# Reordering of the first group's start-up work in layer 0: constant-row loads, their semaphore totals, and the splitting of w2 on ScalarE and VectorE

A Trainium2 kernel in raw Bass, reviewed for correctness before it was run.

## The reference

~~~python
import numpy as np
import jax
import jax.numpy as jnp
def _softmax(x, axis=-1):
    return jax.nn.softmax(x, axis=axis)
def _gelu(x):
    return jax.nn.gelu(x, approximate=True)
def _silu(x):
    return jax.nn.silu(x)
def _sigmoid(x):
    return jax.nn.sigmoid(x)
def _layernorm(x, axis=-1, eps=1e-05):
    m = jnp.mean(x, axis=axis, keepdims=True)
    v = jnp.var(x, axis=axis, keepdims=True)
    return (x - m) / jnp.sqrt(v + eps)
def _scatter_add(tgt, idx, src, axis=0):
    return tgt.at[idx].add(src)
def _segment_sum(src, seg, n):
    return jax.ops.segment_sum(src, seg, n)
kernel_name = 'mk_adj_resnorm_d2_adj_r2_d7da6c'
def setup_inputs(seed: int=0):
    np.random.seed(seed)
    _w = jnp.asarray
    def _rec_inputs():
        import jax
        import jax.numpy as jnp
        _gk = jax.random.key(seed)
        x = -0.0001538 + 1 * jax.random.normal(jax.random.fold_in(_gk, 1), (128, 64, 384), jnp.float32)
        _a = jax.random.bernoulli(jax.random.fold_in(_gk, 2), 0.0625, (128, 64, 64))
        _a = jnp.logical_or(_a, jnp.swapaxes(_a, -1, -2))
        _a = jnp.logical_or(_a, jnp.eye(64, dtype=bool))
        _af = _a.astype(jnp.float32)
        _af = _af * jax.random.uniform(jax.random.fold_in(_gk, 3), (128, 64, 64), jnp.float32, 0.05, 5.06092)
        adj = _af
        return (x, adj)
    x, adj = _rec_inputs()
    def _L0_gnn_setup():
        import jax, jax.numpy as jnp
        import numpy as np
        D_MODEL = 384
        NHEADS = 8
        D_FF = 1536
        B, N = (8, 512)
        EPS = 1e-06
        def _rmsnorm(x, alpha, gamma):
            x = x * jax.lax.rsqrt(jnp.mean(x * x, axis=-1, keepdims=True) + EPS)
            return alpha * x + gamma
        key = jax.random.key(seed)
        ks = jax.random.split(key, 10)
        d, f = (D_MODEL, D_FF)
        s = 1.0 / np.sqrt(d)
        inp = {'x': jax.random.normal(ks[0], (B, N, d), dtype=jnp.float32), 'attn_bias': jax.random.normal(ks[1], (B, N, N), dtype=jnp.float32), 'wq': jax.random.normal(ks[2], (d, d), dtype=jnp.float32) * s, 'bq': jnp.zeros((d,), jnp.float32), 'wk': jax.random.normal(ks[3], (d, d), dtype=jnp.float32) * s, 'bk': jnp.zeros((d,), jnp.float32), 'wv': jax.random.normal(ks[4], (d, d), dtype=jnp.float32) * s, 'bv': jnp.zeros((d,), jnp.float32), 'wo': jax.random.normal(ks[5], (d, d), dtype=jnp.float32) * s, 'bo': jnp.zeros((d,), jnp.float32), 'w1': jax.random.normal(ks[6], (d, f), dtype=jnp.float32) * s, 'b1': jnp.zeros((f,), jnp.float32), 'w2': jax.random.normal(ks[7], (f, d), dtype=jnp.float32) * (1.0 / np.sqrt(f)), 'b2': jnp.zeros((d,), jnp.float32), 'alpha1': jnp.ones((d,), jnp.float32), 'gamma1': jnp.ones((d,), jnp.float32), 'alpha2': jnp.ones((d,), jnp.float32), 'gamma2': jnp.ones((d,), jnp.float32)}
        return inp
    _L0_gnn_all = _L0_gnn_setup()
    _L0_gnn_in = {k: v for k, v in _L0_gnn_all.items() if k in ('wq', 'bq', 'wk', 'bk', 'wv', 'bv', 'wo', 'bo', 'w1', 'b1', 'w2', 'b2', 'alpha1', 'gamma1', 'alpha2', 'gamma2')}
    del _L0_gnn_all
    def _L1_gnn_setup():
        import jax, jax.numpy as jnp
        import numpy as np
        NUM_HEADS = 12
        HIDDEN = 384
        HEAD = HIDDEN // NUM_HEADS
        B, N = (16, 256)
        key = jax.random.key(seed)
        ks = jax.random.split(key, 9)
        s = 0.02
        return {'x': jax.random.normal(ks[0], (B, N, HIDDEN), jnp.float32), 'spatial_encoding': jax.random.normal(ks[1], (B, N, N), jnp.float32), 'edge_encoding': jax.random.normal(ks[2], (B, N, N), jnp.float32), 'Wq': jax.random.normal(ks[3], (HIDDEN, HIDDEN), jnp.float32) * s, 'Wk': jax.random.normal(ks[4], (HIDDEN, HIDDEN), jnp.float32) * s, 'Wv': jax.random.normal(ks[5], (HIDDEN, HIDDEN), jnp.float32) * s, 'bv': jax.random.normal(ks[6], (HIDDEN,), jnp.float32) * s, 'Wo': jax.random.normal(ks[7], (HIDDEN, HIDDEN), jnp.float32) * s, 'bo': jax.random.normal(ks[8], (HIDDEN,), jnp.float32) * s}
    _L1_gnn_all = _L1_gnn_setup()
    _L1_gnn_in = {k: v for k, v in _L1_gnn_all.items() if k in ('Wq', 'Wk', 'Wv', 'bv', 'Wo', 'bo')}
    del _L1_gnn_all
    return {'x': x, 'adj': adj, 'L0_gnn_wq': _L0_gnn_in['wq'], 'L0_gnn_bq': _L0_gnn_in['bq'], 'L0_gnn_wk': _L0_gnn_in['wk'], 'L0_gnn_bk': _L0_gnn_in['bk'], 'L0_gnn_wv': _L0_gnn_in['wv'], 'L0_gnn_bv': _L0_gnn_in['bv'], 'L0_gnn_wo': _L0_gnn_in['wo'], 'L0_gnn_bo': _L0_gnn_in['bo'], 'L0_gnn_w1': _L0_gnn_in['w1'], 'L0_gnn_b1': _L0_gnn_in['b1'], 'L0_gnn_w2': _L0_gnn_in['w2'], 'L0_gnn_b2': _L0_gnn_in['b2'], 'L0_gnn_alpha1': _L0_gnn_in['alpha1'], 'L0_gnn_gamma1': _L0_gnn_in['gamma1'], 'L0_gnn_alpha2': _L0_gnn_in['alpha2'], 'L0_gnn_gamma2': _L0_gnn_in['gamma2'], 'L1_gnn_Wq': _L1_gnn_in['Wq'], 'L1_gnn_Wk': _L1_gnn_in['Wk'], 'L1_gnn_Wv': _L1_gnn_in['Wv'], 'L1_gnn_bv': _L1_gnn_in['bv'], 'L1_gnn_Wo': _L1_gnn_in['Wo'], 'L1_gnn_bo': _L1_gnn_in['bo']}
def reference(x, adj, L0_gnn_wq, L0_gnn_bq, L0_gnn_wk, L0_gnn_bk, L0_gnn_wv, L0_gnn_bv, L0_gnn_wo, L0_gnn_bo, L0_gnn_w1, L0_gnn_b1, L0_gnn_w2, L0_gnn_b2, L0_gnn_alpha1, L0_gnn_gamma1, L0_gnn_alpha2, L0_gnn_gamma2, L1_gnn_Wq, L1_gnn_Wk, L1_gnn_Wv, L1_gnn_bv, L1_gnn_Wo, L1_gnn_bo):
    import jax
    import jax.numpy as jnp
    def _L0_gnn_ref(x, attn_bias, wq, bq, wk, bk, wv, bv, wo, bo, w1, b1, w2, b2, alpha1, gamma1, alpha2, gamma2):
        import jax, jax.numpy as jnp
        import numpy as np
        D_MODEL = 384
        NHEADS = 8
        D_FF = 1536
        B, N = (8, 512)
        EPS = 1e-06
        def _rmsnorm(x, alpha, gamma):
            x = x * jax.lax.rsqrt(jnp.mean(x * x, axis=-1, keepdims=True) + EPS)
            return alpha * x + gamma
        b, n, d = x.shape
        h = NHEADS
        dh = d // h
        scaling = dh ** (-0.5)
        def split_heads(t):
            return t.reshape(b, n, h, dh).transpose(0, 2, 1, 3)
        q = split_heads(x @ wq + bq)
        k = split_heads(x @ wk + bk)
        v = split_heads(x @ wv + bv)
        scores = jnp.einsum('bhqd,bhkd->bhqk', q, k) * scaling
        scores = scores + attn_bias[:, None, :, :]
        attn = jax.nn.softmax(scores, axis=-1)
        ctx = jnp.einsum('bhij,bhjd->bhid', attn, v)
        ctx = ctx.transpose(0, 2, 1, 3).reshape(b, n, d)
        attn_out = ctx @ wo + bo
        x = _rmsnorm(x + attn_out, alpha1, gamma1)
        ff = jax.nn.silu(x @ w1 + b1) @ w2 + b2
        x = _rmsnorm(x + ff, alpha2, gamma2)
        return x
    def _L1_gnn_ref(x, spatial_encoding, edge_encoding, Wq, Wk, Wv, bv, Wo, bo):
        import jax, jax.numpy as jnp
        import numpy as np
        NUM_HEADS = 12
        HIDDEN = 384
        HEAD = HIDDEN // NUM_HEADS
        B, N = (16, 256)
        b, n, h = x.shape
        scale = jnp.asarray(HIDDEN, x.dtype) ** (-0.5)
        q = (x @ Wq.T).reshape(b, n, NUM_HEADS, HEAD)
        k = (x @ Wk.T).reshape(b, n, NUM_HEADS, HEAD)
        v = (x @ Wv.T + bv).reshape(b, n, NUM_HEADS, HEAD)
        bias = (spatial_encoding + edge_encoding)[:, None]
        scores = jnp.einsum('bqhd,bkhd->bhqk', q, k) * scale + bias
        row_nonzero = jnp.any(scores != 0, axis=-1, keepdims=True)
        scores = jnp.where(row_nonzero, scores, -jnp.inf)
        p = jax.nn.softmax(scores, axis=-1)
        p = jnp.nan_to_num(p)
        out = jnp.einsum('bhqk,bkhd->bqhd', p, v).reshape(b, n, h)
        return out @ Wo.T + bo
    x = _layernorm(x + _L0_gnn_ref(x, adj, L0_gnn_wq, L0_gnn_bq, L0_gnn_wk, L0_gnn_bk, L0_gnn_wv, L0_gnn_bv, L0_gnn_wo, L0_gnn_bo, L0_gnn_w1, L0_gnn_b1, L0_gnn_w2, L0_gnn_b2, L0_gnn_alpha1, L0_gnn_gamma1, L0_gnn_alpha2, L0_gnn_gamma2), axis=-1)
    x = _layernorm(x + _L1_gnn_ref(x, adj, adj, L1_gnn_Wq, L1_gnn_Wk, L1_gnn_Wv, L1_gnn_bv, L1_gnn_Wo, L1_gnn_bo), axis=-1)
    return x
_drawn_inputs = setup_inputs
def setup_inputs(seed=0):
    import zlib
    import numpy as np
    out = dict(_drawn_inputs(seed))
    spreads = {'L0_gnn_bq': (0.0, 0.642),
     'L0_gnn_bk': (0.0, 0.8),
     'L0_gnn_bv': (0.0, 0.1),
     'L0_gnn_bo': (0.0, 0.1),
     'L0_gnn_b1': (0.0, 0.335),
     'L0_gnn_b2': (0.0, 0.1),
     'L0_gnn_alpha1': (1.0, 0.2),
     'L0_gnn_gamma1': (1.0, 0.2),
     'L0_gnn_alpha2': (1.0, 0.2),
     'L0_gnn_gamma2': (1.0, 0.2)}
    factors = {'L1_gnn_Wq': 8.0, 'L1_gnn_Wk': 8.0, 'L1_gnn_bv': 6.316, 'L1_gnn_bo': 3.0}
    for name, (base, spread) in spreads.items():
        noise = np.random.default_rng([zlib.crc32(name.encode()), seed]).standard_normal(out[name].shape)
        drawn = base * np.exp(spread * noise) if base else spread * noise
        out[name] = jnp.asarray(drawn.astype(out[name].dtype))
    for name, factor in factors.items():
        out[name] = (out[name] * factor).astype(out[name].dtype)
    return out
~~~

## The kernel before

This version passed the check below.

Parts that the change does not touch are left out, as marked.

~~~python
from contextlib import ExitStack
import concourse.bass as bass
from concourse import mybir
F32 = mybir.dt.float32
F32R = mybir.dt.float32r
ALU = mybir.AluOpType
ACT = mybir.ActivationFunctionType
AX_X = mybir.AxisListType.X
P = 128
GRAPHS, NODES, D = 128, 64, 384
TOKENS = GRAPHS * NODES
TILES = 2
GROUP = TILES * P
GB = GROUP // NODES
NG = TOKENS // GROUP
KT = D // P
H0, H1 = 8, 12
DH0, DH1 = D // H0, D // H1
F = 1536
FC = F // P
FP = FC // 2
RING = 3
EPS_RMS, EPS_LN = 1e-6, 1e-5
ROOT = float(D) ** -0.5
SCALE0, SCALE1 = float(DH0) ** -0.5, float(D) ** -0.5
def head_blocks(heads):
    dh = D // heads
    blocks, span = [], []
    for t in range(KT):
        own = [h for h in range(heads) if h * dh < (t + 1) * P and (h + 1) * dh > t * P]
        span.append((len(blocks), len(blocks) + len(own), own[0]))
        blocks += [(t, h) for h in own]
    return blocks, span
BLOCKS0, SPAN0 = head_blocks(H0)
BLOCKS1, SPAN1 = head_blocks(H1)
NB0, NB1 = len(BLOCKS0), len(BLOCKS1)
def wait(eng, sem, value):
    if not isinstance(value, int) or value > 0:
        eng.wait_ge(sem, value)
def layer0(nc, block, sem, x, xT, adj, w, w_next, x2, shared):
    VW = DH0 + 1
    VE = H0 // 2 * VW
    with ExitStack() as ctx:
        def sb(name, shape, dt=F32):
            return ctx.enter_context(nc.sbuf_tensor(name, shape, dt))
        bank = [ctx.enter_context(nc.psum_tensor(f"a_bank{i}", [P, 512], F32)) for i in range(8)]
        A, B, ACC = bank[0:3], bank[3:6], bank[6:8]
        wide = {"wq": D, "wk": D, "wv": 2 * VE, "wo": D, "w1": F, "w2": D}
        tall = {n: FC if n == "w2" else KT for n in wide}
        W = {n: [sb(f"a_{n}_{s}", [P, tall[n], wide[n]], F32R) for s in ("hi", "lo")] for n in ("w1", "w2")}
        attn_W, ident = shared["W"], shared["ident"]
        for n in ("wq", "wk", "wv", "wo"):
            W[n] = [part[:, :, 0:wide[n]] for part in attn_W[n]]
        rows = {n: sb(f"a_{n}", [P, D]) for n in ("bo", "alpha1", "gamma1", "b2", "alpha2", "gamma2")}
        bv = sb("a_bv", [P, 2, H0 // 2, VW])
        mask = sb("a_mask", [P, NB0])
        kbias = sb("a_kbias", [P, NB0])
        bq, bk, b1 = sb("a_bq", [P, KT]), sb("a_bk", [P, KT]), sb("a_b1", [P, FC])
        half, eps_rms, eps_ln = (shared[n] for n in ("half", "eps_rms", "eps_ln"))
        sizes = [("xt_raw", KT * GROUP), ("x_bo", TILES * D), ("x_res", TILES * D),
                 ("q", KT * GROUP), ("k_blocks", GB * NB0 * NODES), ("v_nat", TILES * 2 * VE),
# ... lines 62 to 69 left out
        STAGE_AT = sum(n for name, n in sizes[:[name for name, _ in sizes].index("q")])
# ... lines 71 to 90 left out
        zsum, nmean, nmean_c = (sb(f"a_{n}", [P, TILES]) for n in ("zsum", "nmean", "nmean_c"))
        bias_loaded, const_loaded, row_set = sem("bias_loaded"), sem("const_loaded"), sem("row_set")
        xt_loaded, x_loaded, res_loaded, adj_loaded, x2_stored = (
            sem(n) for n in ("xt_loaded", "x_loaded", "res_loaded", "adj_loaded", "x2_stored"))
# ... lines 95 to 111 left out
        SLOT = KT * 2 * shared["VE1"]
        first = [(n, w[n], attn_W[n], 0, KT, wide[n], i) for i, n in enumerate(("wq", "wk", "wv", "wo"))]
        parts = {"w1": [(t, c, 512) for t in range(KT) for c in range(0, F, 512)],
                 "w2": [(t, 0, D) for t in range(FC)]}
        start = {name: sum(n for _, n in sizes[:i]) for i, (name, _) in enumerate(sizes)}
        slots = {"w1": [work[:, start[n] + i * 512:start[n] + (i + 1) * 512] for n in ("x_bo", "x1") for i in range(3)],
                 "w2": [work[:, start["silu"] + i * D:start["silu"] + (i + 1) * D] for i in range(4)]}
        third = [(n, w_next[m], attn_W[n], 0, KT, 2 * shared["VE1"] if n == "wv" else D, i)
                 for i, (n, m) in enumerate(zip(("wq", "wk", "wv", "wo"), ("Wq", "Wk", "Wv", "Wo")))]
        first_loaded = [sem(f"first_loaded{i}") for i in range(4)]
        part_loaded = {n: [sem(f"{n}_loaded{i}") for i in range(len(slots[n]))] for n in slots}
        part_hi, part_lo = ({n: sem(f"{n}_{s}_done") for n in slots} for s in ("hi", "lo"))
        third_loaded = [sem(f"third_loaded{i}") for i in range(4)]
        third_hi, third_lo, third_set = (sem(n) for n in ("third_hi", "third_lo", "third_set"))
        def stage(piece):
            return work[:, STAGE_AT + piece[6] * SLOT:STAGE_AT + piece[6] * SLOT + KT * piece[5]]
        def load_piece(sp, piece, loaded, dh):
            name, dram, _, t, k, cols, _ = piece
            src = dram.rearrange("(t p) c -> p t c", p=P)
            dst = stage(piece).rearrange("p (k c) -> p k c", k=KT)
            if name != "wv":
                sp.dma_start(dst, src).then_inc(loaded, 16)
                return
            dst = stage(piece).rearrange("p (k r h c) -> p k r h c", k=KT, r=2, c=dh + 1)
            src = src.rearrange("p k (h r d) -> p k r h d", r=2, d=dh)
            for kk in range(KT):
                for r in range(2):
                    sp.dma_start(dst[:, kk, r, :, 0:dh], src[:, kk, r]).then_inc(loaded, 16)
        def pieces_of(piece):
            return 16 * (2 * KT if piece[0] == "wv" else 1)
        def halves(piece, s):
            return piece[2][s][:, :, 0:piece[5]]
        def part(name, i, s):
            t, c, n = parts[name][i]
            return W[name][s][:, t, c:c + n]
        def staged(name, i):
            return slots[name][i % len(slots[name])][:, 0:parts[name][i][2]]
        N_BIAS = 4 + 2
        N_CONST = 3 + len(rows) + 2
        last = {}
        @block.sync
        def _(sp):
            def load_xt(g):
                wait(sp, xt_lo, g)
                for k in range(KT):
                    sp.dma_start(xt_raw[:, k * GROUP:(k + 1) * GROUP], xT[k, g]).then_inc(xt_loaded, 16)
            def load_adj(g):
                wait(sp, biased, TILES * g)
                sp.dma_start(adj_in[:], adj[g]).then_inc(adj_loaded, 16)
            def load_x(g):
                wait(sp, y1_done, TILES * g)
                sp.dma_start(x_bo, x[g]).then_inc(x_loaded, 16)
            def load_res(g):
                wait(sp, z_done, TILES * g)
                sp.dma_start(x_res, x[g]).then_inc(res_loaded, 16)
            def swap_v(g, t):
                a, b = TILES * t, TILES * t + 1
                sp.wait_ge(v_done, TILES * g + t + 1)
                sp.dma_start(v_pairs[64:P, a, VE:2 * VE], v_nat[0:64, t, VE:2 * VE]).then_inc(v_swapped[t], 16)
                sp.dma_start(v_pairs[0:64, b, 0:VE], v_nat[64:P, t, 0:VE]).then_inc(v_swapped[t], 16)
            def store(g):
                sp.wait_ge(x2_done, TILES * (g + 1))
                sp.dma_start(x2[g], z).then_inc(x2_stored, 16)
            def load_row(dst, name):
                sp.dma_start(dst[:], w[name].rearrange("(a d) -> a d", a=1).broadcast_to([P, D])).then_inc(const_loaded, 16)
            def load_bv(row, name, dh, heads, loaded):
                src = w[name].rearrange("(a h r d) -> a r h d", a=1, r=2, d=dh)
                for r in range(2):
                    sp.dma_start(row[:, r, :, 0:dh], src[:, r].broadcast_to([P, heads // 2, dh])).then_inc(loaded, 16)
            def load_consts():
                for dst, name in ((shared["mask"], "mask1"), (b1, "b1")):
                    sp.dma_start(dst[:], w[name]).then_inc(const_loaded, 16)
                for name in rows:
                    load_row(rows[name], name)
                sp.wait_ge(part_lo["w1"], len(parts["w1"]))
                load_x(0)
                load_row(shared["bo"], "bo1")
                load_bv(shared["bv"], "bv1", DH1, H1, const_loaded)
            load_xt(0)
            for i in range(2):
                load_piece(sp, first[i], first_loaded[i], DH0)
            for dst, name in ((bq, "bq"), (bk, "bk"), (mask, "mask0"), (ident, "ident")):
                sp.dma_start(dst[:], w[name]).then_inc(bias_loaded, 16)
            sp.wait_ge(stage_set, 1)
            load_piece(sp, first[2], first_loaded[2], DH0)
            sp.wait_ge(row_set, 1)
            load_bv(bv, "bv", DH0, H0, bias_loaded)
            load_piece(sp, first[3], first_loaded[3], DH0)
            load_adj(0)
            def load_parts(name, which):
                for i in which:
                    t, c, n = parts[name][i]
                    if i >= len(slots[name]):
                        sp.wait_ge(part_lo[name], i - len(slots[name]) + 1)
                    sp.dma_start(staged(name, i), w[name][t * P:(t + 1) * P, c:c + n]).then_inc(
                        part_loaded[name][i % len(slots[name])], 16)
            def load_third():
                sp.wait_ge(third_set, 1)
                for i, piece in enumerate(third):
                    load_piece(sp, piece, third_loaded[i], DH1)
            def step(g, att=True, ffn=True, late=True, more=True):
                if att:
                    if more:
                        load_xt(g + 1)
                    if not ffn:
                        load_parts("w1", range(0, 6))
                        load_parts("w2", range(0, 2))
                        sp.wait_ge(pairs_zeroed, 1)
                    for t in range(TILES):
                        swap_v(g, t)
                    if not ffn:
                        load_parts("w2", range(2, 4))
                        load_parts("w1", range(6, 9))
                        load_consts()
                        load_parts("w2", range(4, FC))
                    if more:
                        load_adj(g + 1)
                elif ffn:
                    load_third()
                if late:
# ... lines 232 to 234 left out
                if att and more:
                    load_x(g + 1)
            step(0, ffn=False, late=False)
            step(1, late=False)
# ... lines 239 to 244 left out
        def _(pe):
# ... lines 246 to 249 left out
            def qk(g):
                wait(pe, xt_lo, g + 1)
                for u in range(3):
                    if isinstance(g, int) and g == 0:
                        pe.wait_ge(w_lo, 1 if u == 0 else 2)
                    if isinstance(g, int) and g == 1:
                        pe.wait_ge(*((q_done, u + 1) if u < 2 else (k_done, 1)))
                    elif not isinstance(g, int) or g > 1:
                        pe.wait_ge(silu_done, FP * (g - 1) - 2 + u)
                    for s in range(2):
# ... lines 260 to 296 left out
            def turn_p(g, t):
                if isinstance(g, int) and g == 0:
                    pe.wait_ge(bias_loaded, 16 * N_BIAS)
                pe.wait_ge(exp_done, TILES * g + t + 1)
                if t == 0:
# ... lines 302 to 342 left out
            def ffn1(f, p, att):
                if isinstance(f, int) and f == 0 and p == 0:
                    pe.wait_ge(part_lo["w1"], len(parts["w1"]))
                if p == 0:
                    pe.wait_ge(x1t_lo, TILES * (f + 1))
# ... lines 348 to 351 left out
                for s in range(2):
                    m = 2 * p + s
                    for k in range(KT):
                        r = mm3(A[p % 3][:, s * GROUP:(s + 1) * GROUP],
                                [W["w1"][j][:, k, m * P:(m + 1) * P] for j in range(2)],
                                [x1_t[j][:, k, :] for j in range(2)], k == 0, k == KT - 1)
                r.then_inc(f1_mm, 1)
            def ffn2(f, p):
                pe.wait_ge(hid_lo, FP * f + p + 1)
                if p == 0:
                    wait(pe, y2_done, TILES * f)
                    if isinstance(f, int) and f == 0:
                        pe.wait_ge(part_lo["w2"], FC)
                for s in range(2):
                    for t in range(TILES):
                        c = s * GROUP + t * P
                        r = mm3(ACC[t][:, 0:D], [hid[j][:, p % RING, c:c + P] for j in range(2)],
                                [W["w2"][j][:, 2 * p + s, :] for j in range(2)],
                                p == 0 and s == 0, p == FP - 1 and s == 1)
                r.then_inc(f2_mm, 1)
            def step(g, att=True, ffn=True, more=True):
                f = g - 1
                if att and not (isinstance(g, int) and g == 1):
                    qk(g)
                if ffn:
# ... lines 377 to 384 left out
                if att:
                    for t in range(TILES):
                        scores(g, t, ffn)
                if att and not ffn:
                    qk(g + 1)
                if ffn:
# ... lines 391 to 423 left out
        def _(act):
            def high(piece, loaded, done):
                act.wait_ge(loaded, pieces_of(piece))
                act.activation(halves(piece, 0), stage(piece).rearrange("p (k c) -> p k c", k=KT), ACT.Copy).then_inc(done, 1)
            def part_high(name, which):
                for i in which:
                    act.wait_ge(part_loaded[name][i % len(slots[name])], 16 * (i // len(slots[name]) + 1))
                    act.activation(part(name, i, 0), staged(name, i), ACT.Copy).then_inc(part_hi[name], 1)
            def split_x(g):
# ... lines 433 to 457 left out
            def hidden(f, p):
                act.wait_ge(f1_mm, FP * f + p + 1)
                if isinstance(f, int) and f == 0 and p == 0:
                    act.wait_ge(part_lo["w2"], FC)
                wait(act, hid_lo, FP * f + p - 1)
                for s in range(2):
# ... lines 464 to 492 left out
            for i in range(1, 4):
                high(first[i], first_loaded[i], w_hi)
            act.wait_ge(bias_loaded, 16 * N_BIAS)
            act.wait_ge(kbias_set, 1)
            def step(g, att=True, ffn=True, late=True, more=True):
                f, e = g - 1, g - 2
                fresh = att and not ffn
                if att:
                    take_q(g)
# ... lines 502 to 506 left out
                if ffn:
                    hidden(f, 0)
                if fresh:
                    split_x(g + 1)
                    act.wait_ge(pairs_zeroed, 1)
                if att:
                    for t in range(TILES):
                        keep_v(g, t)
                if ffn:
                    hidden(f, 1)
                if fresh:
                    part_high("w1", range(0, 6))
                if att:
                    for t in range(TILES):
                        exp(g, t)
                if fresh:
                    part_high("w1", range(6, 9))
                if ffn:
                    hidden(f, 2)
                if att:
                    for t in range(TILES):
                        take_pt(g, t)
                if ffn:
                    for p in (3, 4):
                        if not att:
                            high(third[p - 3], third_loaded[p - 3], third_hi)
                        hidden(f, p)
                if fresh:
                    part_high("w2", range(0, 4))
                elif att and more:
                    split_x(g + 1)
                if att:
                    for t in range(TILES):
                        ctxt_high(g, t)
                elif ffn:
                    high(third[2], third_loaded[2], third_hi)
                if ffn:
                    hidden(f, 5)
                if fresh:
                    part_high("w2", range(4, 8))
                    act.wait_ge(const_loaded, 16 * N_CONST)
                if att:
                    for t in range(TILES):
                        square(x1, y1_done, ssq1, sq1_done, TILES * g + t + 1, t, ctxt[:, t, :])
                if fresh:
                    part_high("w2", range(8, FC))
                if not att and ffn:
                    high(third[3], third_loaded[3], third_hi)
                if ffn and att:
                    mean_square(f)
            step(0, ffn=False, late=False)
            step(1, late=False)
            with act.Fori(2, NG - 1) as g:
                step(g)
            step(NG - 1, more=False)
            step(NG, att=False)
            last["scalar"] = (lambda: mean_square(NG - 1), lambda: variance(NG - 1))
        @block.vector
        def _(dve):
            dve.memset(bv[:], 1.0)
            dve.memset(shared["bv"][:], 1.0).then_inc(row_set, 1)
            dve.memset(stage(first[2]), 0.0).then_inc(stage_set, 1)
            def low(piece, hi, count, done):
                dve.wait_ge(hi, count)
                dve.tensor_tensor(halves(piece, 1), stage(piece).rearrange("p (k c) -> p k c", k=KT),
                                  halves(piece, 0).bitcast(F32), ALU.subtract).then_inc(done, 1)
            def part_low(which):
                for i in which:
                    dve.wait_ge(part_hi["w2"], i + 1)
                    dve.tensor_tensor(part("w2", i, 1), staged("w2", i), part("w2", i, 0).bitcast(F32),
                                      ALU.subtract).then_inc(part_lo["w2"], 1)
            def split_x(g):
                dve.wait_ge(xt_hi, g + 1)
                dve.tensor_tensor(xt[1][:].rearrange("p k n -> p (k n)"), xt_raw,
                                  xt[0][:].bitcast(F32).rearrange("p k n -> p (k n)"), ALU.subtract).then_inc(xt_lo, 1)
            def take_k(g):
                dve.wait_ge(qk_mm, 3 * g + 3)
                wait(dve, s_mm, TILES * g)
# ... lines 585 to 606 left out
            def soften(g, t):
# ... lines 608 to 612 left out
                dve.scalar_tensor_tensor(out=s, in0=B[1 + t][:, :].rearrange("p (h n) -> p h n", h=H0), scalar=SCALE0,
                                         in1=adj_in[:, t, :].unsqueeze(1).broadcast_to([P, H0, NODES]),
                                         op0=ALU.mult, op1=ALU.add).then_inc(biased, 1)
                dve.wait_ge(biased, TILES * g + t + 1)
                dve.tensor_reduce(smax[:, t, :], s, AX_X, ALU.max).then_inc(maxed, 1)
                dve.wait_ge(maxed, TILES * g + t + 1)
                dve.tensor_tensor(s, s, smax[:, t, :].unsqueeze(2).broadcast_to([P, H0, NODES]),
                                  ALU.subtract).then_inc(shifted, 1)
            def take_ctx(g, t):
# ... lines 622 to 626 left out
                dve.tensor_tensor(ctxt[:, t, :].rearrange("p (h c) -> p h c", h=H0), o[:, :, 0:DH0],
                                  rden[:, t, :].unsqueeze(2).broadcast_to([P, H0, DH0]), ALU.mult).then_inc(ctx_done, 1)
            def ctxt_low(g, t):
                dve.wait_ge(ctxt_hi, TILES * g + t + 1)
# ... lines 631 to 639 left out
            def scale_x1(g, t):
                dve.wait_ge(rstd1_done, g + 1)
                dve.scalar_tensor_tensor(out=x1[:, t, :], in0=x1[:, t, :], scalar=rstd1[:, t:t + 1], in1=rows["alpha1"][:],
                                         op0=ALU.mult, op1=ALU.mult).then_inc(x1_scaled, 1)
            def take_y2(f, t):
# ... lines 645 to 649 left out
            def rms_norm(e):
                dve.wait_ge(rstd2_done, e + 1)
                for t in range(TILES):
                    dve.scalar_tensor_tensor(out=z[:, t, :], in0=z[:, t, :], scalar=rstd2[:, t:t + 1],
                                             in1=rows["alpha2"][:], op0=ALU.mult, op1=ALU.mult).then_inc(z_scaled, 1)
                dve.wait_ge(xres_done, e + 1)
                for t in range(TILES):
# ... lines 657 to 668 left out
            split_x(0)
            for i in range(1, 4):
                low(first[i], w_hi, i + 1, w_lo)
            dve.wait_ge(bias_loaded, 16 * N_BIAS)
            dve.wait_ge(w_lo, len(first))
            for k in range(KT):
                b0, b1_, _h = SPAN0[k]
                r = dve.tensor_scalar(kbias[:, b0:b1_], mask[:, b0:b1_], bk[:, k:k + 1], None, ALU.mult)
            r.then_inc(kbias_set, 1)
            def step(g, att=True, ffn=True, late=True, more=True):
                f, e = g - 1, g - 2
                fresh = att and not ffn
                if ffn:
                    for t in range(TILES):
                        x1t_low(f, t)
                if att:
                    take_k(g)
                    for t in range(TILES):
                        take_v(g, t)
                elif ffn:
                    dve.wait_ge(o_mm, TILES * NG)
                    dve.memset(stage(third[2]), 0.0).then_inc(third_set, 1)
                if late:
                    layer_norm(e)
                if ffn:
                    hidden_low(f, 0)
                    hidden_low(f, 1)
                if fresh:
                    split_x(g + 1)
                if att:
                    for t in range(TILES):
                        soften(g, t)
                if fresh:
                    part_low(range(0, 4))
                if ffn:
                    hidden_low(f, 2)
                if ffn:
                    if not att:
                        low(third[0], third_hi, 1, third_lo)
                    hidden_low(f, 3)
                if att:
                    for t in range(TILES):
                        take_ctx(g, t)
                if ffn:
                    if not att:
                        low(third[1], third_hi, 2, third_lo)
                    hidden_low(f, 4)
                if att and more and not fresh:
                    split_x(g + 1)
                if att:
                    for t in range(TILES):
                        ctxt_low(g, t)
                elif ffn:
                    low(third[2], third_hi, 3, third_lo)
                if ffn:
                    hidden_low(f, 5)
                if fresh:
                    part_low(range(4, 8))
                    dve.wait_ge(part_lo["w1"], len(parts["w1"]))
                if att:
                    for t in range(TILES):
                        take_y1(g, t)
                if fresh:
                    part_low(range(8, FC))
                    dve.wait_ge(const_loaded, 16 * N_CONST)
                if att:
                    for t in range(TILES):
                        scale_x1(g, t)
                elif ffn:
                    low(third[3], third_hi, 4, third_lo)
                if ffn:
                    for t in range(TILES):
                        take_y2(f, t)
                if ffn and att:
                    rms_norm(f)
            step(0, ffn=False, late=False)
            step(1, late=False)
            with dve.Fori(2, NG - 1) as g:
                step(g)
            step(NG - 1, more=False)
            step(NG, att=False)
            last["vector"] = (lambda: rms_norm(NG - 1), lambda: layer_norm(NG - 1))
        @block.gpsimd
        def _(pool):
            pool.memset(half[:], -0.5).then_inc(half_set, 1)
            pool.memset(eps_rms[:], EPS_RMS).then_inc(half_set, 1)
            pool.memset(eps_ln[:], EPS_LN).then_inc(half_set, 1)
            pool.wait_ge(half_set, 3)
            pool.wait_ge(w_lo, len(first))
            pool.memset(v["v_pairs"], 0.0).then_inc(pairs_zeroed, 1)
            def part_low():
                for i in range(len(parts["w1"])):
                    pool.wait_ge(part_hi["w1"], i + 1)
                    pool.tensor_tensor(part("w1", i, 1), staged("w1", i), part("w1", i, 0).bitcast(F32),
                                       ALU.subtract).then_inc(part_lo["w1"], 1)
            def add_row(tensor, row, t):
                return pool.tensor_tensor(tensor[:, t, :], tensor[:, t, :], rows[row][:], ALU.add)
            def bias_x(g):
                pool.wait_ge(x_loaded, 16 * (g + 1))
                for t in range(TILES):
                    r = add_row(x_bo, "bo", t)
                r.then_inc(xbo_done, 1)
            def bias_res(e):
                pool.wait_ge(res_loaded, 16 * (e + 1))
                for t in range(TILES):
                    r = add_row(x_res, "gamma2", t)
                r.then_inc(xres_done, 1)
            def root(g, mean_sq, ready, ms, ms_done, eps, out, done):
                pool.wait_ge(ready, TILES * (g + 1))
                pool.tensor_tensor(ms[:], mean_sq[:], eps[:], ALU.add).then_inc(ms_done, 1)
                pool.wait_ge(ms_done, g + 1)
                pool.tensor_tensor(out[:], ms[:], half[:], ALU.pow).then_inc(done, 1)
            def step(g, att=True, ffn=True, late=True, more=True):
                f, e = g - 1, g - 2
                if late:
                    root(e, ssq3, sq3_done, ms3, ms3_done, eps_ln, rstd3, rstd3_done)
                if ffn:
                    bias_res(f)
                if att and not ffn:
                    part_low()
                    pool.wait_ge(const_loaded, 16 * N_CONST)
                if att:
                    bias_x(g)
                if att:
                    root(g, ssq1, sq1_done, ms1, ms1_done, eps_rms, rstd1, rstd1_done)
                    for t in range(TILES):
                        pool.wait_ge(x1_scaled, TILES * g + t + 1)
                        add_row(x1, "gamma1", t).then_inc(x1_done, 1)
                if ffn:
                    root(f, ssq2, sq2_done, ms2, ms2_done, eps_rms, rstd2, rstd2_done)
                if att:
                    for t in range(TILES):
                        pool.wait_ge(x1_done, TILES * g + t + 1)
                        wait(pool, y2_done, TILES * (g - 1) + t + 1)
                        pool.tensor_tensor(x1_b2[:, t, :], x1[:, t, :], rows["b2"][:], ALU.add).then_inc(x1b2_done, 1)
            step(0, ffn=False, late=False)
            step(1, late=False)
            with pool.Fori(2, NG - 1) as g:
                step(g)
            step(NG - 1, more=False)
            step(NG, att=False)
            last["gpsimd"] = lambda: root(NG - 1, ssq3, sq3_done, ms3, ms3_done, eps_ln, rstd3, rstd3_done)
    return last, {"f1_mm": (f1_mm, FP * NG), "silu_done": (silu_done, FP * NG), "y2_done": (y2_done, TILES * NG),
                  "third_lo": (third_lo, len(third)), "x2_stored": x2_stored}
def layer1(nc, block, sem, x2, adj, out, shared, last, free):
    VW = DH1 + 1
    VE = H1 // 2 * VW
    S = H1 * NODES
    with ExitStack() as ctx:
        def sb(name, shape, dt=F32):
            return ctx.enter_context(nc.sbuf_tensor(name, shape, dt))
        one = [ctx.enter_context(nc.psum_tensor(f"b_bank{i}", [P, 512], F32)) for i in range(4)]
        two = [ctx.enter_context(nc.psum_tensor(f"b_banks{i}", [P, 1024], F32)) for i in range(2)]
        W = {n: shared["W"][n.lower()] for n in ("Wq", "Wk", "Wv", "Wo")}
        ident, mask, bo = shared["ident"], shared["mask"], shared["bo"]
        half, eps_ln, bv = shared["half"], shared["eps_ln"], shared["bv"]
        x_in, res, y = sb("b_x", [P, TILES, D]), sb("b_res", [P, TILES, D]), sb("b_y", [P, TILES, D])
        adj_in, bias = sb("b_adj", [P, TILES, NODES]), sb("b_bias", [P, TILES, NODES])
# ... lines 827 to 852 left out
        def _(sp):
            def load_x(g):
                wait(sp, xt_mm, TILES * g)
                sp.dma_start(x_in[:], x2[g]).then_inc(x_loaded, 16)
# ... lines 857 to 871 left out
            sp.wait_ge(free["x2_stored"], 16 * (NG - 1))
            load_x(0)
            load_adj(0)
            def step(g, front=True, back=True, late=True, more=True):
                if front and more:
                    load_x(g + 1)
                if front and not back:
                    last["sync"]()
                if late:
# ... lines 881 to 1024 left out
        def _(act):
# ... lines 1026 to 1064 left out
            def step(g, front=True, back=True, more=True):
                b = g - 1
                if front:
                    take_q(g)
                if front and not back:
                    last["scalar"][1]()
                if back:
# ... lines 1072 to 1096 left out
        def _(dve):
# ... lines 1098 to 1118 left out
            def soften(g, t):
# ... lines 1120 to 1124 left out
                dve.scalar_tensor_tensor(out=s, in0=two[t][:, 0:S].rearrange("p (h n) -> p h n", h=H1), scalar=SCALE1,
                                         in1=bias[:, t, :].unsqueeze(1).broadcast_to([P, H1, NODES]),
                                         op0=ALU.mult, op1=ALU.add).then_inc(biased, 1)
                dve.wait_ge(biased, TILES * g + t + 1)
# ... lines 1129 to 1131 left out
            def take_ctx(g, t):
# ... lines 1133 to 1141 left out
                dve.tensor_tensor(ctxt[:, t, :].rearrange("p (h c) -> p h c", h=H1), o[:, :, 0:DH1],
                                  rden[:, t, :].unsqueeze(2).broadcast_to([P, H1, DH1]), ALU.mult).then_inc(ctx_done, 1)
            def ctxt_low(g, t):
                dve.wait_ge(ctxt_hi, TILES * g + t + 1)
# ... lines 1146 to 1167 left out
            def step(g, front=True, back=True, late=True, more=True):
                b = g - 1
                if front:
                    take_k(g)
                if front and not back:
                    last["vector"][1]()
                if late:
# ... lines 1175 to 1202 left out
        def _(pool):
# ... lines 1204 to 1207 left out
            def bias_res(g):
                pool.wait_ge(res_loaded, 16 * (g + 1))
                for t in range(TILES):
                    r = pool.tensor_tensor(res[:, t, :], res[:, t, :], bo[:], ALU.add)
                r.then_inc(res_done, 1)
            def shift(g, t):
                s, p = (b[:, t, :].rearrange("p (h n) -> p h n", h=H1) for b in (score, prob))
                pool.wait_ge(maxed, TILES * g + t + 1)
                wait(pool, pt_mm, TILES * (g - 1) + t + 1)
                pool.tensor_tensor(p, s, smax[:, t, :].unsqueeze(2).broadcast_to([P, H1, NODES]),
                                   ALU.subtract).then_inc(shifted, 1)
            def root(g):
# ... lines 1220 to 1223 left out
            def step(g, front=True, back=True, more=True):
                if front and not back:
                    last["gpsimd"]()
                if front:
# ... lines 1228 to 1241 left out
def program(nc, a, out):
    x2 = nc.dram_tensor("x2", (TOKENS, D), F32).ap()
    def groups(ap):
        return ap.rearrange("(g t p) d -> g p t d", t=TILES, p=P)
    xT = a["xT"].rearrange("(k p) (g n) -> k g p n", p=P, n=GROUP)
    w0 = {n: a[f"L0_gnn_{n}"] for n in ("wq", "bq", "wk", "bk", "wv", "bv", "wo", "bo", "w1", "b1", "w2", "b2",
                                        "alpha1", "gamma1", "alpha2", "gamma2")}
    w0 |= {"ident": a["ident"], "mask0": a["mask0"]}
    w1 = {n: a[f"L1_gnn_{n}"] for n in ("Wq", "Wk", "Wv", "Wo")}
    w0 |= {"mask1": a["mask1"], "bv1": a["L1_gnn_bv"], "bo1": a["L1_gnn_bo"]}
    VE1 = H1 // 2 * (DH1 + 1)
    with ExitStack() as ctx:
        def sb(name, shape, dt=F32):
            return ctx.enter_context(nc.sbuf_tensor(name, shape, dt))
        def sem(name):
            return ctx.enter_context(nc.semaphore(name))
        shared = {"W": {n: [sb(f"{n}_{s}", [P, KT, 2 * VE1 if n == "wv" else D], F32R) for s in ("hi", "lo")]
                        for n in ("wq", "wk", "wv", "wo")},
                  "ident": sb("ident", [P, P]), "mask": sb("mask_l1", [P, NB1]), "bo": sb("bo_l1", [P, D]),
                  "bv": sb("bv_l1", [P, 2, H1 // 2, DH1 + 1]), "VE1": VE1}
        shared |= {n: sb(n, [P, TILES]) for n in ("half", "eps_rms", "eps_ln")}
        block = ctx.enter_context(nc.Block())
        last, free = layer0(nc, block, sem, groups(a["x"]), xT, groups(a["adj"]), w0, w1, groups(x2), shared)
        layer1(nc, block, sem, groups(x2), groups(a["adj"]), groups(out), shared, last, free)
def kernel(**inputs):
    import numpy as np
    import concourse.bacc as bacc
    from concourse.bass_utils import run_bass_kernel_spmd
    def block_mask(heads, blocks):
        rows = np.arange(P)[:, None]
        tile = np.array([t for t, _ in blocks])[None, :]
        head = np.array([h for _, h in blocks])[None, :]
        return ((rows + P * tile) // (D // heads) == head).astype(np.float32)
    host = {}
    for name, value in inputs.items():
# ... lines 1277 to 1290 left out
    for name, value in host.items():
        arrays[f"in_{name}"] = value
        args[name] = nc.dram_tensor(f"in_{name}", value.shape, F32, kind="ExternalInput").ap()
    out = nc.dram_tensor("out", (TOKENS, D), F32, kind="ExternalOutput").ap()
# ... lines 1295 to 1298 left out
~~~

## The change

The change shortens the path to the first group's normalised x1. The `bo` row moves to the early bias batch, so GpSimd can add it to x as soon as x arrives, and the other rows are loaded before the wait that guards x. Parts of the high and low splits of w2, which nothing before the first feed-forward needs, move behind the attention context, the squares or the scaling of x1. Waits on the remaining constants move to just before their first readers.

~~~diff
--- before.py
+++ after.py
@@ -145,10 +145,10 @@
             t, c, n = parts[name][i]
             return W[name][s][:, t, c:c + n]
         def staged(name, i):
             return slots[name][i % len(slots[name])][:, 0:parts[name][i][2]]
-        N_BIAS = 4 + 2
-        N_CONST = 3 + len(rows) + 2
+        N_BIAS = 5 + 2
+        N_CONST = 3 + len(rows) - 1 + 2
         last = {}
         @block.sync
         def _(sp):
             def load_xt(g):
@@ -171,22 +171,23 @@
                 sp.dma_start(v_pairs[0:64, b, 0:VE], v_nat[64:P, t, 0:VE]).then_inc(v_swapped[t], 16)
             def store(g):
                 sp.wait_ge(x2_done, TILES * (g + 1))
                 sp.dma_start(x2[g], z).then_inc(x2_stored, 16)
-            def load_row(dst, name):
-                sp.dma_start(dst[:], w[name].rearrange("(a d) -> a d", a=1).broadcast_to([P, D])).then_inc(const_loaded, 16)
+            def load_row(dst, name, loaded):
+                sp.dma_start(dst[:], w[name].rearrange("(a d) -> a d", a=1).broadcast_to([P, D])).then_inc(loaded, 16)
             def load_bv(row, name, dh, heads, loaded):
                 src = w[name].rearrange("(a h r d) -> a r h d", a=1, r=2, d=dh)
                 for r in range(2):
                     sp.dma_start(row[:, r, :, 0:dh], src[:, r].broadcast_to([P, heads // 2, dh])).then_inc(loaded, 16)
             def load_consts():
+                for name in rows:
+                    if name != "bo":
+                        load_row(rows[name], name, const_loaded)
+                sp.wait_ge(part_lo["w1"], len(parts["w1"]))
+                load_x(0)
                 for dst, name in ((shared["mask"], "mask1"), (b1, "b1")):
                     sp.dma_start(dst[:], w[name]).then_inc(const_loaded, 16)
-                for name in rows:
-                    load_row(rows[name], name)
-                sp.wait_ge(part_lo["w1"], len(parts["w1"]))
-                load_x(0)
-                load_row(shared["bo"], "bo1")
+                load_row(shared["bo"], "bo1", const_loaded)
                 load_bv(shared["bv"], "bv1", DH1, H1, const_loaded)
             load_xt(0)
             for i in range(2):
                 load_piece(sp, first[i], first_loaded[i], DH0)
@@ -195,8 +196,9 @@
             sp.wait_ge(stage_set, 1)
             load_piece(sp, first[2], first_loaded[2], DH0)
             sp.wait_ge(row_set, 1)
             load_bv(bv, "bv", DH0, H0, bias_loaded)
+            load_row(rows["bo"], "bo", bias_loaded)
             load_piece(sp, first[3], first_loaded[3], DH0)
             load_adj(0)
             def load_parts(name, which):
                 for i in which:
@@ -541,16 +543,14 @@
                 elif ffn:
                     high(third[2], third_loaded[2], third_hi)
                 if ffn:
                     hidden(f, 5)
-                if fresh:
-                    part_high("w2", range(4, 8))
-                    act.wait_ge(const_loaded, 16 * N_CONST)
                 if att:
                     for t in range(TILES):
                         square(x1, y1_done, ssq1, sq1_done, TILES * g + t + 1, t, ctxt[:, t, :])
                 if fresh:
-                    part_high("w2", range(8, FC))
+                    part_high("w2", range(4, FC))
+                    act.wait_ge(const_loaded, 16 * N_CONST)
                 if not att and ffn:
                     high(third[3], third_loaded[3], third_hi)
                 if ffn and att:
                     mean_square(f)
@@ -697,10 +697,8 @@
                     split_x(g + 1)
                 if att:
                     for t in range(TILES):
                         soften(g, t)
-                if fresh:
-                    part_low(range(0, 4))
                 if ffn:
                     hidden_low(f, 2)
                 if ffn:
                     if not att:
@@ -708,8 +706,10 @@
                     hidden_low(f, 3)
                 if att:
                     for t in range(TILES):
                         take_ctx(g, t)
+                if fresh:
+                    part_low(range(0, 4))
                 if ffn:
                     if not att:
                         low(third[1], third_hi, 2, third_lo)
                     hidden_low(f, 4)
@@ -722,19 +722,20 @@
                     low(third[2], third_hi, 3, third_lo)
                 if ffn:
                     hidden_low(f, 5)
                 if fresh:
-                    part_low(range(4, 8))
                     dve.wait_ge(part_lo["w1"], len(parts["w1"]))
                 if att:
                     for t in range(TILES):
                         take_y1(g, t)
                 if fresh:
-                    part_low(range(8, FC))
+                    part_low(range(4, 6))
                     dve.wait_ge(const_loaded, 16 * N_CONST)
                 if att:
                     for t in range(TILES):
                         scale_x1(g, t)
+                if fresh:
+                    part_low(range(6, FC))
                 elif ffn:
                     low(third[3], third_hi, 4, third_lo)
                 if ffn:
                     for t in range(TILES):
@@ -785,11 +786,13 @@
                 if ffn:
                     bias_res(f)
                 if att and not ffn:
                     part_low()
+                    pool.wait_ge(bias_loaded, 16 * N_BIAS)
+                if att:
+                    bias_x(g)
+                if att and not ffn:
                     pool.wait_ge(const_loaded, 16 * N_CONST)
-                if att:
-                    bias_x(g)
                 if att:
                     root(g, ssq1, sq1_done, ms1, ms1_done, eps_rms, rstd1, rstd1_done)
                     for t in range(TILES):
                         pool.wait_ge(x1_scaled, TILES * g + t + 1)
~~~

## The check

The check is the build for the chip, then a run in the instruction-level simulator with its race detector on. The run must end, and the outputs must be finite and agree with the reference within bounds. The ways it can end:

A. it passes
B. a data race: two accesses to the same memory (SBUF, PSUM or DRAM) that nothing orders, a PSUM bank conflict among them
C. a semaphore race: a wait that different increments can meet, or an increment or clear that is not ordered with a wait and can change what the wait sees
D. deadlock or hang: instructions wait on each other for ever, whether the build finds the cycle, the simulator stops, or the run times out
E. NaN or inf turns up in an output or on the way
F. wrong values: finite, but they differ from the reference by more than the check allows
G. a read of memory that was never written or still holds another tile's data, or an access out of bounds
H. the build refuses the kernel: no space, an operand or instruction that the hardware rules do not allow, or a check of the builder such as low-precision accumulation
I. the chip stops the program with an error

## The review, before the run

**Semaphore totals.**
- `bias_loaded` now receives bq, bk, mask0, ident, two bv pieces and bo. That is 7 DMAs, and `N_BIAS = 5 + 2` matches.
- `const_loaded` receives five rows, mask1, b1, bo1 and two bv1 pieces. That is 10, and `3 + len(rows) - 1 + 2` is 10.
- The visible waits use the full totals, so no partial sum is mistaken for completion.

**Readers of the moved rows.** All safe.
- `bias_x(0)` reads `rows["bo"]` after Pool's new `bias_loaded` wait.
- `scale_x1` reads alpha1 after VectorE's `const_loaded` wait. Pool's gamma1 and b2 adds follow its own wait.
- ScalarE needs b1 only in `hidden` at step 1, and it waits at the end of step 0. `square` needs none of these rows.

**Staging reuse.** Safe.
- `load_x(0)` still follows `sp.wait_ge(part_lo["w1"], len(parts["w1"]))`, which protects the w1 slots in x_bo. VectorE keeps the same wait before `take_y1`, for the slots in x1.
- w2 uses four slots, and piece i >= 4 waits for `part_lo["w2"]` to reach i - 3. `hidden` waits for all 12 before it uses the silu region.

**Step 0 for a cycle.**
- VectorE runs `take_ctx`, then w2 lows 0–3, `ctxt_low`, `take_y1`, lows 4–5, the const wait, `scale_x1`, then lows 6–11.
- ScalarE splits w2 pieces 0–3 before `ctxt_high`, so the first four lows can run. It splits 4–11 after the squares.
- The sync engine issues every constant before `load_parts("w2", range(4, FC))`, so VectorE's const wait does not depend on later w2 pieces.
- Pieces 4–7 need lows 0–3, which are already counted. Pieces 8–11 need counts 5–8, which lows 4–5 and the start of 6–11 supply.
- `scale_x1` needs `rstd1_done`, which needs the squares. ScalarE now issues those before pieces 4–11. Step 0 finishes.

**Step 1 on VectorE: the place that deserves the least trust.** The old text was `if att:` scale_x1, `elif ffn:` low(third[3]). The new text puts another `if` between them:

`if fresh:` / `part_low(range(6, FC))` / `elif ffn:` / `low(third[3], third_hi, 4, third_lo)`

The `elif` now belongs to `fresh`, which is `att and not ffn`.
- At `step(0, ffn=False)`, fresh is true and the w2 lows run, as meant.
- At `step(1, late=False)`, att and ffn are both true, so fresh is false and the `elif ffn` branch runs. Before the change it ran only at `step(NG, att=False)`. Now it also runs in every trip of the Fori and at NG - 1.

`low` begins with `dve.wait_ge(hi, count)`, so VectorE waits at step 1 for `third_hi >= 4`. The value there is 0.
- ScalarE raises `third_hi` only under `not att`, at step NG = 32.
- Those raises need `third_loaded`, from `load_third`, which the sync engine also runs only at step NG.
- `load_third` waits for `third_set`, which VectorE itself raises at step NG.

VectorE is stuck in front of `take_y2(0, t)`, so `y2_done` stays at 0. ScalarE's `mean_square(0)` at the end of step 1 needs that result, Pool's `root(f, ssq2, ...)` needs `sq2_done`, and PE's `ffn2(1, 0)` waits for y2_done of 2. No engine can reach step 32. The Trainium skill's page on debugging hangs lists an unsatisfiable set of semaphore waits as a cause of a hang, and this is one.

**Could something else come first?** Writing `W["wo"]` low at step 1 would corrupt live weights, but the wait stands in front of that write and never passes. Excess `third_lo` increments are likewise never reached. The build has no shape, space or dtype change to refuse: the new DMA has the form of the old row loads. The visible step 0 ordering shows no race or unwritten read.

Chances: A 2%, B 2%, C 1%, D 92%, E 0.5%, F 1%, G 0.5%, H 0.5%, I 0.5%.

Forecast: D.

## The result

The version deadlocked.

~~~text
DeadlockException: Deadlock detected!
simulate(): machine quiescent with 30 timeline(s) still parked — deadlock:
  core 0 I-176: parked on SemWait { wait: SyncWait { sync_type: semaphore, id: 139, ant_name: Some("v_done"), wait_mode: sem_ge_reg, wait_value: None, wait_reg: Some("SP_tmp_173") }, receive_overhead_ns: 0 }
  core 0 I-1904: parked on DeviceAcquire { device: Engine { engine: Activation, component: WAIT_STAGE }, role: OTHER, parts: DeviceParts { mask: 65535, mode: 0 } }
  core 0 I-1904: parked on SemWait { wait: SyncWait { sync_type: semaphore, id: 149, ant_name: Some("y2_done"), wait_mode: sem_ge_imm, wait_value: Some(1), wait_reg: None }, receive_overhead_ns: 8 }
  core 0 I-1906: parked on DeviceAcquire { device: Engine { engine: Activation, component: WAIT_STAGE }, role: OTHER, parts: DeviceParts { mask: 65535, mode: 0 } }
  core 0 I-1908: parked on DeviceAcquire { device: Engine { engine: Activation, component: WAIT_STAGE }, role: OTHER, parts: DeviceParts { mask: 65535, mode: 0 } }
  core 0 I-2379: parked on SemWait { wait: SyncWait { sync_type: semaphore, id: 188, ant_name: Some("third_hi"), wait_mode: sem_ge_imm, wait_value: Some(4), wait_reg: None }, receive_overhead_ns: 7 }
  core 0 I-2381: parked on DeviceAcquire { device: Engine { engine: DVE, component: WAIT_STAGE }, role: OTHER, parts: DeviceParts { mask: 65535, mode: 0 } }
  core 0 I-2744: parked on SemWait { wait: SyncWait { sync_type: semaphore, id: 132, ant_name: Some("sq2_done"), wait_mode: sem_ge_imm, wait_value: Some(2), wait_reg: None }, receive_overhead_ns: 35 }
  core 0 I-2746: parked on DeviceAcquire { device: Engine { engine: Pool, component: WAIT_STAGE }, role: OTHER, parts: DeviceParts { mask: 65535, mode: 0 } }
  core 0 I-2748: parked on DeviceAcquire { device: Engine { engine: Pool, component: WAIT_STAGE }, role: OTHER, parts: DeviceParts { mask: 65535, mode: 0 } }
  core 0 I-865: parked on DeviceAcquire { device: Engine { engine: PE, component: WAIT_STAGE }, role: OTHER, parts: DeviceParts { mask: 65535, mode: 0 } }
  core 0 I-865: parked on SemWait { wait: SyncWait { sync_type: semaphore, id: 138, ant_name: Some("x1t_lo"), wait_mode: sem_ge_reg, wait_value: None, wait_reg: Some("PE_tmp_840") }, receive_overhead_ns: 29 }
  core 0 I-866: parked on DeviceAcquire { device: Engine { engine: PE, component: WAIT_STAGE }, role: OTHER, parts: DeviceParts { mask: 65535, mode: 0 } }
  core 0 I-867: parked on DeviceAcquire { device: Engine { engine: PE, component: WAIT_STAGE }, role: OTHER, parts: DeviceParts { mask: 65535, mode: 0 } }
[cut]
~~~

## The repair

A later version passed the same check. Against the failing version:

~~~diff
--- before.py
+++ after.py
@@ -729,19 +729,19 @@
                         take_y1(g, t)
                 if fresh:
                     part_low(range(4, 6))
                     dve.wait_ge(const_loaded, 16 * N_CONST)
                 if att:
                     for t in range(TILES):
                         scale_x1(g, t)
                 if fresh:
                     part_low(range(6, FC))
-                elif ffn:
+                if ffn and not att:
                     low(third[3], third_hi, 4, third_lo)
                 if ffn:
                     for t in range(TILES):
                         take_y2(f, t)
                 if ffn and att:
                     rms_norm(f)
             step(0, ffn=False, late=False)
             step(1, late=False)
             with dve.Fori(2, NG - 1) as g:
~~~

## Why

**The lines.** In VectorE's step the change placed a new `if` between an `if att:` and its `elif`:

`if fresh:`
`part_low(range(6, FC))`
`elif ffn:`
`low(third[3], third_hi, 4, third_lo)`

Before, the `elif ffn` belonged to `if att:`, so it ran only with att false and ffn true. That happens only at `step(NG, att=False)`, where NG is 8192 / 256 = 32. Afterwards it belongs to `if fresh:`, and `fresh` is `att and not ffn`. The branch now runs wherever ffn is true: at step 1, in every Fori trip, at NG - 1 and at NG. The first of these is `step(1, late=False)`.

**Waiter and holder in code order.**
- VectorE, step 1: `low` opens with `dve.wait_ge(hi, count)`, here third_hi >= 4. After it come `take_y2(0, t)` and `rms_norm(0)`.
- ScalarE, step 1: the last call is `mean_square(0)`. ScalarE's four increments of `third_hi` come much later, in step 32, all in branches that need att false.

VectorE in step 1 therefore waits for increments that ScalarE makes in step 32. ScalarE stands at the end of step 1 and waits for `y2_done`, which `take_y2` supplies behind VectorE's stuck wait. These two engines close the cycle. A second obstacle lies behind it: `third_loaded` depends on `load_third`, which waits for `third_set`, and VectorE raises `third_set` in its own step 32.

**The tool's lines.**
- I-2379 is parked on `third_hi` with `wait_value: Some(4)`. The only wait on `third_hi` for 4 in the code shown is in `low(third[3], third_hi, 4, third_lo)`, the line under the captured `elif`.
- I-1904 on Activation is parked on `y2_done` with an immediate of 1, which is TILES * 0 + 0 + 1. An immediate means a step with an integer g, and the value 1 puts it in step 1. Since `y2_done` has not reached 1, VectorE has not finished `take_y2(0, 0)`.
- I-2744 is parked on `sq2_done` >= 2. This is `root(f, ssq2, ...)` for f = 0 in Pool's step 1, and it follows ScalarE.
- PE I-865 is parked on `x1t_lo` with a register value. PE is thus inside its Fori. The wait needs `x1t_low(1, t)`, which opens VectorE's step 2, and that step never begins.
- The sync engine waits on `v_done` with a register value, as in `swap_v` with a loop g. It is also behind step 1.

**The repair.** One line changes: `elif ffn:` becomes `if ffn and not att:`. This is the old condition written out, and it no longer depends on its neighbour. The low split of `third[3]` again runs only at step NG, where ScalarE and the sync engine do their part. `take_y2(0, t)` follows `scale_x1` directly at step 1. This cures the cause: the wait remains and can now be met.

Everything else in the change stands in the version that passed: the `bo` row in the bias batch, the new totals of 7 and 10, the load order and the later w2 splits. The totals and the new order did not cause the deadlock; the block with the w2 lows 6–11 took part only by capturing the `elif`.

**Not settled.** The tool's list is cut. The bodies of `mean_square`, `take_y2`, `x1t_low` and the raiser of `v_done` are among the lines left out, so those links rest on semaphore names, values and call order. Had the wait been met early, `low` would have written over wo's low half in use; that is not run.

## On a chip

The fault would hang on a chip too: the increments VectorE waits for come after work that needs VectorE's own later instructions, and nothing but the program raises `third_hi`. This rests on the code and on the Trainium skill's page "Debugging Trainium Hangs", which names unsatisfiable semaphore waits as a cause of hangs; a chip run is not shown.

## The review in hindsight

The review was right. The deciding step was to ask which `if` the untouched line `elif ffn:` now answers to, and then to evaluate `fresh` for each call: at `step(1, late=False)` it is false while ffn is true. It then searched for every place that raises `third_hi` and found all of them at step NG, which turned a misplaced branch into a wait that can never be met. The run shows that very wait, value 4.

One detail was less exact. For PE the review named `ffn2(1, 0)` and its wait on `y2_done`; the run shows PE already parked on `x1t_lo` inside its Fori. VectorE's `x1t_low` for f = 1 stands in a step it does not reach. The forecast does not depend on this.

## What to carry to other kernels

When an `if` block is inserted directly before the `elif` or `else` of another `if`, at the same indentation, read the unchanged branch again: it now belongs to the new `if`. Evaluate its condition for every call of the step function, first, second, loop, last and drain, and not only for the call the new block was meant for. If the branch begins with a semaphore wait, find every line that raises that semaphore and the trip it runs in; if the count cannot be reached without a raiser in a later trip that itself needs the waiter to get past this wait, it is a deadlock.
